# A change to a kernel

A Trainium2 kernel in raw Bass. Each change is traced through the code before it is run; then its result is given, and at the end why.

## The inputs

The reference program's inputs, by name, type and shape:

~~~text
x: float32 [3125, 128]
src: int32 [50000]
dst: int32 [50000]
edge_attr_4: float32 [50000, 4]
L0_gnn_enc_W: float32 [4, 128]
L0_gnn_enc_b: float32 [128]
L0_gnn_eW1: float32 [384, 256]
L0_gnn_eb1: float32 [256]
L0_gnn_eW2: float32 [256, 128]
L0_gnn_eb2: float32 [128]
L0_gnn_eg: float32 [128]
L0_gnn_ebeta: float32 [128]
L0_gnn_nW1: float32 [256, 256]
L0_gnn_nb1: float32 [256]
L0_gnn_nW2: float32 [256, 128]
L0_gnn_nb2: float32 [128]
L0_gnn_ng: float32 [128]
L0_gnn_nbeta: float32 [128]
~~~

## The kernel

This version passes the check below. Parts that the changes do not touch are left out, as marked.

~~~python
from contextlib import ExitStack
import concourse.bass as bass
from concourse import mybir
F32, F16, F8, I32 = mybir.dt.float32, mybir.dt.float16, mybir.dt.float8e4, mybir.dt.int32
ALU = mybir.AluOpType
ACT = mybir.ActivationFunctionType
AX = mybir.AxisListType
ds = bass.ds
P = 128
N, E = 3125, 50000
D, H, RAW, STEPS, EPS = 128, 256, 4, 4, 1e-5
TPG = 4
GE = TPG * P
G1 = -(-E // GE)
NT = -(-N // P)
NPAD = NT * P
G2 = (E + NT * (GE - 1)) // GE
G2 += G2 % 2
LAST = E - (G1 - 1) * GE
CH = 5
NCH = NT // CH
CW = CH * P
EP, EC = 125, 400
# ... lines 24 to 26 left out
HOLD = 2
R12 = 12
# ... lines 29 to 41 stand in the diff
def build_program(nc, attr_t, x_in, src_in, dst_in, attr_in, enc_W, enc_b, eW1, eb1, eW2, eb2, eg, ebeta,
                  nW1, nb1, nW2, nb2, ng, nbeta, out):
    ctx = ExitStack()
    with ctx:
        def sb(name, shape, dt):
            return ctx.enter_context(nc.sbuf_tensor(name, shape, dt))
# ... lines 48 to 57 left out
        attr16 = dram("attr16", [3, RAW * E], F16)
        records = dram("records", [G2 * GE, 8], I32)
        agg_deg = sb("agg_deg", [P, 2, NPAD], F32)
        agg, degree = agg_deg[:, 0, :], agg_deg[:, 1, :]
        x0_all = sb("x0_all", [P, NT, D], F32)
        x_all = sb("x_all", [P, NT, D], F32)
        xT_all = sb("xT_all", [P, NPAD], F32)
        idx_all = sb("idx_all", [P, G2, TPG], I32)
        rel_all = sb("rel_all", [P, TPG, P], F32)
        win = sb("win", [1, P], I32)
        half_win = sb("half_win", [1, 2, P], I32)
        half_low = sb("half_low", [P, 2], F32)
        half_wide = sb("half_wide", [P, 2], F32)
# ... lines 71 to 76 stand in the diff
        w2_hi = sb("w2_hi", [P, 2, D], F16)
        w2_lo = sb("w2_lo", [P, 2, D], F16)
        v_bias = sb("v_bias", [P, GE], F16)
        g_row = sb("g_row", [P, D], F32)
        v_row = sb("v_row", [P, D], F32)
        v_mean = sb("v_mean", [P, 1], F32)
        nw1 = sb("nw1", [P, 2, H], F32)
        nw2 = sb("nw2", [P, 2, D], F32)
        w_pq = sb("w_pq", [P, 2, H], F32)
        nb1_col = sb("nb1_col", [P, 2], F32)
        u_bias = sb("u_bias", [P, D], F16)
        ng_row = sb("ng_row", [P, D], F32)
        nbeta_row = sb("nbeta_row", [P, D], F32)
        p_bias = sb("p_bias", [P, H], F16)
        p_bias32 = sb("p_bias32", [1, H], F32)
        beta_w1 = sb("beta_w1", [1, H], F32)
# ... lines 93 to 99 left out
        enc_bd = sb("enc_bd", [TPG * RAW + 1, TPG, D], F32)
        enc16 = sb("enc16", [3 * 32, TPG * D], F16)
# ... lines 102 to 106 left out
        def take(words, dt=F32):
            a = cut[0]
            cut[0] += words
            assert cut[0] <= ARENA, cut[0]
            v = arena[:, a:a + words]
            return v if dt == F32 else v.bitcast(dt)
# ... lines 113 to 120 left out
        rows = [take(TPG * H, F16).rearrange("p (t c) -> p t c", t=TPG) for _ in range(R)]
# ... lines 122 to 141 left out
        bag = take(CH * 2).rearrange("p (t s) -> p t s", t=CH)
        vf = take(CH)
# ... lines 144 to 149 stand in the diff
        hN = [take(2 * CW).rearrange("p (k e) -> p k e", k=2) for _ in range(2)]
        sqn = [take(CW) for _ in range(2)]
# ... lines 152 to 165 left out
        cut[0] = SCRATCH
        d_grp = take(GE)
        s_grp = take(GE)
# ... lines 169 to 177 stand in the diff
        def gtake(words, dt=F32):
            a = gcut[0]
# ... lines 180 to 192 left out
        g_ones = gtake(EC)
        g_cnt = gtake(NT)
# ... lines 195 to 197 left out
        g_tri = gtake(P)
# ... lines 199 to 204 left out
        attr_32 = xT_all[0:EP, 0:AW]
        attr_hi = xT_all[0:EP, AW:AW + AW // 2].bitcast(F16)
        attr_lo = xT_all[0:EP, AW + AW // 2:2 * AW].bitcast(F16)
        psum = ctx.enter_context(nc.psum_tensor("psum", [P, 8, 512], F32))
# ... lines 209 to 215 left out
        def nothing(*unused):
# ... lines 217 to 224 left out
        SU = Sems("setup")
        GS = Sems("general")
        Z = Sems("init")
        ES = Sems("edge")
        ND = Sems("node")
        fenced = sem("fenced")
        phase = sem("phase")
# ... lines 232 to 236 left out
        def newton(dve, v, y, tmp, chain, base, a=0, b=NEWTON_OPS):
            for n in range(a, min(b, NEWTON_OPS)):
# ... lines 239 to 254 left out
                else:
                    x = dve.scalar_tensor_tensor(y, tmp, 1.5 * ROOT_C2, y, ALU.add, ALU.mult)
                x.then_inc(chain, 1)
        def setup_sp(sp):
# ... lines 259 to 319 stand in the diff
            sp.wait_ge(GS("fill"), 1)
            rows_a = records.rearrange("(a b) w -> a (b w)", b=8)
            for a in range(0, G2 * GE // 8, P):
                n = min(P, G2 * GE // 8 - a)
                sp.dma_start(rows_a[a:a + n, :], g_fill[0:n, :]).then_inc(GS("filled"), 16)
            sp.wait_ge(GS("filled"), 16 * len(range(0, G2 * GE // 8, P)))
            sp.sem_inc(GS("ready"), 1)
            sp.wait_ge(GS("sorted"), 1)
            sp.dma_start(g_all, records.rearrange("(g e) w -> g e w", e=GE)).then_inc(GS("back"), 16)
# ... lines 329 to 338 stand in the diff
                      allow_small_or_imprecise_dtypes=True).then_inc(SU("const"), 1)
            pool.iota(part_int[:, :], pattern=[[0, 1]], base=0, channel_multiplier=1).then_inc(SU("const"), 1)
            pool.iota(node_iota[:, :], pattern=[[1, P]], base=0, channel_multiplier=0,
                      allow_small_or_imprecise_dtypes=True).then_inc(SU("const"), 1)
# ... lines 343 to 355 stand in the diff
            pool.tensor_scalar(enc_sign[:, 1:2], enc_sign[:, 0:1], -2.0, 1.0, ALU.mult, ALU.add).then_inc(SU("split"), 1)
            pool.wait_ge(SU("w"), NW)
            pool.tensor_copy(enc14[:, :], enc32[:, :]).then_inc(SU("split"), 1)
            pool.wait_ge(SU("split"), 5)
            pool.tensor_scalar(enc14[:, :], enc14[:, :], enc_sign[:, 1:2], None, ALU.mult).then_inc(SU("split"), 1)
            pool.wait_ge(SU("split"), 6)
            pool.tensor_scalar(enc32[:, :], enc32[:, :], enc_sign[:, 0:1], None, ALU.mult).then_inc(SU("split"), 1)
# ... lines 363 to 368 stand in the diff
                               base=-1, pattern=[[1, P]], channel_multiplier=-1).then_inc(GS("tri"), 1)
            pool.wait_ge(GS("pos"), 1)
            pool.wait_ge(GS("ready"), 1)
            def column_pair(j):
                for k in range(2):
                    if later(j):
                        pool.wait_ge(GS(f"put{k}"), 16 * j)
                    pool.tensor_copy(g_stage[k], g_rec[:, ds(2 * j + k, 1), :].rearrange("p a w -> p (a w)")).then_inc(GS("staged"), 1)
                    pool.tensor_copy(g_spos[k], g_pos[:, ds(2 * j + k, 1)]).then_inc(GS("staged"), 1)
                    pool.wait_ge(GS("staged"), 4 * j + 2 * k + 2)
                    fence(pool)
                    pool.indirect_dma_start(out=records, out_offset=bass.IndirectOffsetOnAxis(ap=g_spos[k][0:EP, :], axis=0),
                                            in_=g_stage[k][0:EP, :], in_offset=None).then_inc(GS(f"put{k}"), 16)
            column_pair(0)
            with pool.Fori(1, EC // 2) as j:
                column_pair(j)
            for k in range(2):
                pool.wait_ge(GS(f"put{k}"), 16 * (EC // 2))
            pool.sem_inc(GS("sorted"), 1)
        def setup_dve(dve):
            chain = SU("dve")
            n = [0]
            def done(i):
                i.then_inc(chain, 1)
# ... lines 393 to 410 stand in the diff
            done(dve.tensor_reduce(red[0:G1, 10:11], d_grp[0:G1, 0:HALF_E], AX.X, ALU.max))
            done(dve.tensor_reduce(red[0:G1, 11:12], d_grp[0:G1, HALF_E:LAST], AX.X, ALU.max))
            done(dve.tensor_reduce(red[0:G1 - 1, 2:3], d_grp[0:G1 - 1, LAST:GE], AX.X, ALU.max))
# ... lines 414 to 423 left out
            done(dve.scalar_tensor_tensor(red[0:G1, 12:13], part_iota[0:G1, :], float(G1 - LAG - 4), red[0:G1, 12:13], ALU.is_ge, ALU.mult))
            done(dve.tensor_tensor(red[0:G1, 3:4], red[0:G1, 3:4], red[0:G1, 12:13], ALU.max))
            dve.sem_inc(SU("width"), 1)
# ... lines 427 to 445 stand in the diff
            done2(dve.tensor_scalar(red[:, 0:1], red[:, 0:1], float(N - P), None, ALU.min))
            done2(dve.tensor_reduce(half_low[:, :], d_grp.rearrange("g (h e) -> g h e", h=2), AX.X, ALU.min))
            done2(dve.tensor_scalar(half_low[:, :], half_low[:, :], float(N - HALF_N), None, ALU.min))
            done2(dve.tensor_scalar(half_wide[:, :], half_low[:, :], red[:, 0:1], wide_col[:, :], ALU.subtract, ALU.mult))
            done2(dve.tensor_tensor(half_low[:, :], half_low[:, :], half_wide[:, :], ALU.subtract))
            for h in range(2):
                i = dve.tensor_scalar(rel16[:, h * HALF_E:(h + 1) * HALF_E], d_grp[:, h * HALF_E:(h + 1) * HALF_E],
                                      half_low[:, h:h + 1], 255.0, ALU.subtract, ALU.min)
            i.then_inc(SU("rel"), 1)
# ... lines 455 to 508 stand in the diff
            done(dve.tensor_tensor(d_row[:, :], p_bias32[:, :], p_bias[0:1, :], ALU.subtract))
            done(dve.tensor_copy(p_bias[32:33, :], d_row[:, :]))
        def general_dve(dve):
            c = GS("dve")
            n = [0]
            def done(i):
                i.then_inc(c, 1)
                n[0] += 1
                dve.wait_ge(c, n[0])
# ... lines 518 to 537 left out
            dve.sem_inc(GS("counts"), 1)
# ... lines 539 to 546 left out
            for b in range(NT):
                done(dve.tensor_scalar(g_mask[0:EP, :], g_q[0:EP, :], float(b), g_off[0:EP, b:b + 1], ALU.is_equal, ALU.mult))
                done(dve.tensor_tensor(g_acc[0:EP, :], g_acc[0:EP, :], g_mask[0:EP, :], ALU.add))
            dve.tensor_scalar(g_pos[0:EP, :], g_acc[0:EP, :], -1.0, None, ALU.add).then_inc(GS("pos"), 1)
            dve.wait_ge(GS("back"), 16)
# ... lines 552 to 585 stand in the diff
            U = R
            def __init__(self, S, lo, hi):
# ... lines 588 to 606 left out
        class Init:
# ... lines 608 to 610 left out
            def count(self, g):
# ... lines 612 to 614 left out
            def sp(self, sp):
                S, here, count, ring = self.S, self.here, self.count, self.ring
                def load(g):
                    if g not in here:
                        return
                    k = g % R
                    if g - R in here:
                        sp.wait_ge(S("oht"), count(g - R))
                        sp.wait_ge(S("atT"), count(g - R))
                    sp.dma_start(at_in[k][:, 0:TPG * RAW].rearrange("p (t w) -> p t w", t=TPG),
                                 attr_p[g * GE:(g + 1) * GE, :].rearrange("(t p) w -> p t w", t=TPG)).then_inc(S(f"at{k}"), 16)
                    sp.dma_start(rel_b[k], rel_rows[g:g + 1, :].rearrange("a e -> (a e)").partition_broadcast(P)).then_inc(S(f"rb{k}"), 16)
# ... lines 627 to 658 left out
            def pe(self, pe):
                S, here, count, ring = self.S, self.here, self.count, self.ring
# ... lines 661 to 675 left out
                def counts(g):
# ... lines 677 to 711 left out
            def act(self, act):
                S, here, count, ring = self.S, self.here, self.count, self.ring
# ... lines 714 to 814 left out
        I1, I2 = Init(Z, 0, G1, True), Init(Z, G1, G2, False)
# ... lines 816 to 839 left out
                def load(g):
                    if g not in here:
                        return
                    k, k8 = g % R, g % R8
                    if g - R8 in here:
                        sp.wait_ge(S("new"), c(g - R8))
                        sp.wait_ge(S("transposed"), c(g - R8))
                    sp.dma_start(st_in[k8].rearrange("p k e -> p (k e)"), state[g, :, :]).then_inc(S(f"st{k8}"), 16)
                    if g - R in here:
                        sp.wait_ge(S("h"), c(g - R))
                    sp.dma_start(oht[k].bitcast(F32), matrices[g, :, GE // 4:GE // 2]).then_inc(S(f"q{k}"), 16)
                    w = sp.value_load(win[0:1, g:g + 1], min_val=0, max_val=N - P)
                    for part in range(2):
                        sp.dma_start(q_win[k][:, part * H:(part + 1) * H],
                                     q_table[ds(w, P), part * H:(part + 1) * H]).then_inc(S(f"q{k}"), 16)
# ... lines 855 to 1128 left out
        class Fast:
# ... lines 1130 to 1141 left out
            def input_loads(self, sp):
                def load(n):
                    k = n % R
                    if n >= R:
                        sp.wait_ge(Z("oht"), n - R + 1)
                        sp.wait_ge(Z("encm"), n - R + 1)
                    count = min(GE, E - n * GE)
                    sp.dma_start(at14[k][1:KA - 1, 0:count],
                                 attr16.rearrange("k (a e) -> (k a) e", a=RAW)[:, n * GE:n * GE + count]).then_inc(Z(f"at{k}"), 16)
                    sp.dma_start(rel_w[k], rel_rows[n:n + 1, :].rearrange("a e -> (a e)").partition_broadcast(P)).then_inc(Z(f"rb{k}"), 16)
                return load
            def begin_sp(self, sp):
                load = self.input_loads(sp)
# ... lines 1155 to 1157 left out
                for t in range(NT):
                    sp.wait_ge(Z("tab_lo"), t + 1)
                    sp.dma_start(node_tables[:, t * P:(t + 1) * P, :].rearrange("k n e -> n k e"),
# ... lines 1161 to 1172 stand in the diff
                    if n >= 4:
                        pe.wait_ge(self.S("gu"), n - 3)
# ... lines 1175 to 1177 left out
            def begin_pe(self, pe):
# ... lines 1179 to 1187 left out
                def project(t):
# ... lines 1189 to 1191 left out
                    pe.matmul(psum[:, t % R, :], xT_all[:, t * P:(t + 1) * P], w_pq[:, :, :].rearrange("p k h -> p (k h)"),
                              start=True, stop=False, skip_group_check=True)
# ... lines 1194 to 1201 stand in the diff
                        turn(t // TPG + 2)
                    if t in (2, 8):
                        encode((2, 8).index(t))
            def encode_acts(self, act):
                def silu(n):
# ... lines 1207 to 1211 left out
                    act.activation(e0f[n % 2], self.encoded(n), ACT.Silu).then_inc(Z("enc"), 1)
                def high(n):
                    if n >= G1:
                        return
                    act.wait_ge(Z("enc"), n + 1)
# ... lines 1217 to 1220 left out
            def begin_act(self, act):
                def turned(q):
                    first, last = q * TPG, min((q + 1) * TPG, NT)
                    if first >= NT:
                        return
# ... lines 1226 to 1231 stand in the diff
                    act.wait_ge(Z("tab_pq"), t + 1)
                    if t >= R:
# ... lines 1234 to 1241 left out
            def first_matrices(self, dve):
                def matrices_of(n):
# ... lines 1244 to 1251 left out
                    dve.tensor_tensor(oh[n % R12].rearrange("p (t n) -> p t n", t=TPG),
                                      node_iota[:, :].unsqueeze(1).to_broadcast([P, TPG, P]),
                                      rel_all[:, :, n:n + 1].to_broadcast([P, TPG, P]), ALU.is_equal, saturate=False).then_inc(Z("oh"), 1)
                def low(n):
# ... lines 1256 to 1258 left out
                    dve.scalar_tensor_tensor(turned_in[n % RE][:, 1, :], e0f[n % 2], 1.0, turned_in[n % RE][:, 0, :],
                                             ALU.mult, ALU.subtract).then_inc(Z("lo"), 1)
                return matrices_of, low
            def begin_dve(self, dve):
                matrices_of, low = self.first_matrices(dve)
                for k in range(R):
# ... lines 1265 to 1274 stand in the diff
                load_inputs = self.input_loads(sp)
                def store_matrices(n):
# ... lines 1277 to 1319 left out
            def pool(self, pool, s):
                S = self.S
                if s:
# ... lines 1323 to 1328 stand in the diff
                    if n >= R:
                        pool.wait_ge(S("src"), n - R + 1)
                    for t in range(TPG):
# ... lines 1332 to 1336 left out
                        ).then_inc(S(f"rows{n % R}"), 16)
            def pe(self, pe, s, node):
                S = self.S
                first, last = s * G1, (s + 1) * G1 - 1
                def hidden(n):
# ... lines 1342 to 1368 left out
                    for half in range(2):
                        cols = slice(half * D, (half + 1) * D)
# ... lines 1371 to 1429 left out
                encode = self.encodes(pe) if s == 0 else nothing
                if s:
# ... lines 1432 to 1437 stand in the diff
                    turn(n + 1)
                    if n > first:
# ... lines 1440 to 1694 left out
        S1, S2 = Edge(ES, 0, G1, G2), Edge(ES, G1, G2, G2)
        F1 = Fast(ES)
        HALF = CW // 2
# ... lines 1698 to 1704 left out
        class Node:
# ... lines 1706 to 1745 left out
            def pe_parts(self, pe, s):
# ... lines 1747 to 1772 left out
                def tables(c):
# ... lines 1774 to 1786 left out
                    for t in range(CH):
# ... lines 1788 to 1792 left out
                        cols = slice(c * CW + t * P, c * CW + (t + 1) * P)
# ... lines 1794 to 1798 left out
            def act_parts(self, act, s):
                S = self.S
                def hidden(c):
# ... lines 1802 to 1806 left out
                    for j, (half, m) in enumerate(QUARTERS):
                        act.wait_ge(S("hid"), 4 * a + j + 1)
                        act.activation(hN[c % 2][:, m, half * HALF:(half + 1) * HALF], ps_n(c, j), ACT.Silu,
                                       bias=nb1_col[:, m:m + 1]).then_inc(S("act1"), 1)
# ... lines 1811 to 1836 left out
                def normalise(c):
# ... lines 1838 to 1842 left out
                    for t in range(CH):
                        x = act.activation(xf[c % 2][:, t, :], x_all[:, c * CH + t, :], ACT.Identity,
                                           bias=nmf[c % 2][:, t:t + 1], scale=nvf[c % 2][:, t:t + 1])
# ... lines 1846 to 1880 left out
                    def done(n, x):
                        x.then_inc(S("final"), 1)
                        dve.wait_ge(S("final"), steps + n)
# ... lines 1884 to 1905 left out
            def dve(self, dve, s):
# ... lines 1907 to 1913 left out
                        last_norm(c)
                for t in range(CH):
# ... lines 1916 to 1922 stand in the diff
                eng.nop()
                otherwise()
        def step_bias(dve, s, seed=True, seeds=1):
            k = SU("bias")
            dve.tensor_tensor(beta_sum[:, :], beta_sum[:, :], beta_col[:, :], ALU.add).then_inc(k, 1)
            dve.tensor_tensor(p_bias32[:, :], p_bias32[:, :], beta_w1[:, :], ALU.add).then_inc(k, 1)
            dve.wait_ge(k, s * 5 + 2)
            n = [s * 5 + 2]
            def done(i):
                i.then_inc(k, 1)
                n[0] = n[0] + 1
                dve.wait_ge(k, n[0])
            pair_p_bias(done, dve)
# ... lines 1936 to 1942 stand in the diff
                begin(eng, s)
                edges(eng, s)
                end_phase()
                eng.wait_ge(phase, 3 + 3 * s + 1)
                fence(eng)
                edges_extra(eng, s)
                end_phase()
                eng.wait_ge(phase, 3 + 3 * s + 2)
# ... lines 1951 to 1956 stand in the diff
            init_extra(eng)
            end_phase()
            if looped:
                with eng.Fori(0, STEPS - 1) as s:
                    step(s, node)
            else:
                for s in range(STEPS - 1):
                    step(s, node)
            step(STEPS - 1, last_node)
# ... lines 1966 to 1968 left out
        def _(sp):
# ... lines 1970 to 1999 stand in the diff
                F1.begin_act(act)
# ... lines 2001 to 2017 stand in the diff
def kernel(**inputs):
# ... lines 2019 to 2029 left out
    attr_t = _np.ascontiguousarray(_np.asarray(inputs["edge_attr_4"]).T)
# ... lines 2031 to 2035 left out
~~~

## The check

Each version is built for the chip and then run in the instruction-level simulator with its race detector on. The run must end, and the outputs must be finite and agree with the reference within bounds. A version can fail by a data race, a semaphore race, a deadlock, NaN or inf, wrong values, a read of memory that it has not written, or a refusal by the build. The simulator fills memory that was never written with NaN and refuses most reads of bytes that still belong to an earlier tile.

## Change 1, to the kernel above

~~~diff
--- before.py
+++ after.py
@@ -29,13 +29,16 @@
 LAG = 4
 KA = 3 * RAW + 2
 AW = RAW * E // EP
+EVEN = 16
+PARTS = ((0, EP // EVEN * EVEN), (EP // EVEN * EVEN, EP))
+WHOLE = (G1 - 1) // EVEN * EVEN
 EARLY = 4
 SHIFTS = (16, 24, 32, 40, 48)
 HALF_N = P // 2
 HALF_E = GE // 2
 SORT = 15616
 SCRATCH = SORT + GE * 12
-ARENA = SCRATCH + 5440
+ARENA = SCRATCH + 6400
 RSQRT_SEED = float(0x5F3759DF)
 ROOT_C0, ROOT_C1, ROOT_C2 = 1.87661616, -1.25213599, 0.37552002
 NEWTON_OPS = 9
@@ -71,6 +74,7 @@
         wide_col = sb("wide_col", [P, 1], F32)
         part_cmp = sb("part_cmp", [P, 1], F32)
         part_int = sb("part_int", [P, 1], I32)
+        part_half = sb("part_half", [P, 1], I32)
         flag = sb("flag", [1, 1], I32)
         w1_hi = sb("w1_hi", [P, H], F16)
         w1_lo = sb("w1_lo", [P, H], F16)
@@ -144,6 +148,9 @@
         nvf = [take(CH) for _ in range(2)]
         nmf = [take(CH) for _ in range(2)]
         ntf = take(CH)
+        tmpw = take(GE)
+        tmpv = take(GE)
+        red = take(16)
         cut[0] = 0
         pq = [take(2 * H, F16).rearrange("p (k s e) -> p k s e", s=2, k=2) for _ in range(CH)]
         cut[0] = rows_at
@@ -169,9 +176,6 @@
         d_int = take(GE, I32)
         s_int = take(GE, I32)
         rel16 = take(GE // 2, F16)
-        tmpw = take(GE)
-        tmpv = take(GE)
-        red = take(16)
         cut[0] = 0
         gp = arena[:, 0:SORT]
         gcut = [0]
@@ -259,61 +263,45 @@
             def load(dst, src, name="w"):
                 sp.dma_start(dst, src).then_inc(SU(name), 16)
             sp.wait_ge(SU("pads"), 2)
-            load(d_int[0:G1 - 1, :], dst_in[0:(G1 - 1) * GE].rearrange("(g e) -> g e", e=GE), "dst")
-            load(d_int[G1 - 1:G1, 0:LAST], dst_in[(G1 - 1) * GE:E].rearrange("(g e) -> g e", g=1), "dst")
-            load(s_int[0:G1 - 1, :], src_in[0:(G1 - 1) * GE].rearrange("(g e) -> g e", e=GE), "src")
-            load(s_int[G1 - 1:G1, 0:LAST], src_in[(G1 - 1) * GE:E].rearrange("(g e) -> g e", g=1), "src")
-            load(attr_32, attr_t.rearrange("a e -> (a e)").rearrange("(p c) -> p c", p=EP), "attr")
-            load(w_pq[:, 0, :], eW1[D:2 * D, :], "w")
-            load(w_pq[:, 1, :], eW1[2 * D:3 * D, :], "w")
-            load(tmpw[:, 0:H], eW1[0:D, :], "w")
-            load(tmpv[:, 0:2 * D].rearrange("p (k f) -> p k f", k=2), eW2.rearrange("(k p) f -> p k f", k=2), "w")
-            load(nw1[:, :, :], nW1.rearrange("(k p) f -> p k f", k=2), "w")
-            load(nw2[:, :, :], nW2.rearrange("(k p) f -> p k f", k=2), "w")
-            load(g_row[:, :], eg.partition_broadcast(P), "w")
-            load(v_row[:, :], eb2.partition_broadcast(P), "w")
-            load(ng_row[:, :], ng.partition_broadcast(P), "w")
-            load(nbeta_row[:, :], nbeta.partition_broadcast(P), "w")
-            for k in range(2):
-                load(nb1_col[:, k:k + 1], nb1[k * P:(k + 1) * P].rearrange("(p a) -> p a", a=1), "w")
+            for tile, edges, name in ((d_int, dst_in, "dst"), (s_int, src_in, "src")):
+                for a, b in ((0, WHOLE), (WHOLE, G1 - 1)):
+                    load(tile[a:b, :], edges[a * GE:b * GE].rearrange("(g e) -> g e", e=GE), name)
+                load(tile[G1 - 1:G1, 0:LAST], edges[(G1 - 1) * GE:E].rearrange("(g e) -> g e", g=1), name)
+            flat = attr_t.rearrange("a e -> (a e)").rearrange("(p c) -> p c", p=EP)
+            for a, b in PARTS:
+                load(attr_32[a:b, :], flat[a:b, :], "attr")
+            load(p_bias32[:, :], eb1.rearrange("(a f) -> a f", a=1), "w")
             load(beta_col[:, :], ebeta.rearrange("(p a) -> p a", a=1), "w")
             for row in (0, KA - 1):
                 load(enc32[row:row + 1, :], enc_b.rearrange("(a f) -> a f", a=1), "w")
             for part in range(3):
                 load(enc32[1 + part * RAW:1 + (part + 1) * RAW, :], enc_W, "w")
-            load(p_bias32[:, :], eb1.rearrange("(a f) -> a f", a=1), "w")
+            load(tmpv[:, 0:2 * D].rearrange("p (k f) -> p k f", k=2), eW2.rearrange("(k p) f -> p k f", k=2), "w")
+            load(nw1[:, :, :], nW1.rearrange("(k p) f -> p k f", k=2), "w")
+            load(nw2[:, :, :], nW2.rearrange("(k p) f -> p k f", k=2), "w")
+            load(g_row[:, :], eg.partition_broadcast(P), "w")
+            load(ng_row[:, :], ng.partition_broadcast(P), "w")
+            load(nbeta_row[:, :], nbeta.partition_broadcast(P), "w")
+            for k in range(2):
+                load(nb1_col[:, k:k + 1], nb1[k * P:(k + 1) * P].rearrange("(p a) -> p a", a=1), "w")
             load(tmpv[0:1, 2 * D:3 * D], eb2.rearrange("(a f) -> a f", a=1), "w")
             load(tmpv[0:1, 3 * D:4 * D], nb2.rearrange("(a f) -> a f", a=1), "w")
-            sp.wait_ge(SU("zeroed"), 1)
-            for t in range(TPG):
-                load(enc_bd[t * RAW:(t + 1) * RAW, t, :], enc_W, "w")
-                load(enc_bd[TPG * RAW:TPG * RAW + 1, t, :], enc_b.rearrange("(a f) -> a f", a=1), "w")
-            sp.wait_ge(SU("xzero"), 1)
-            whole = N // P
-            for t in range(0, whole, 4):
-                load(x0_all[:, t:t + 4, :], x_in[t * P:(t + 4) * P, :].rearrange("(t p) f -> p t f", p=P), "x")
-            load(x0_all[0:N - whole * P, whole, :], x_in[whole * P:N, :], "x")
-            sp.wait_ge(SU("flag"), 1)
-            with sp.If(sp.value_load(flag[0:1, 0:1], min_val=0, max_val=1) > 0):
-                general_sp(sp)
-            with sp.Else():
-                sp.nop()
+            for part, count, rows in ((0, 1, attr_hi), (2, 1, attr_hi), (1, 2, attr_lo)):
+                sp.wait_ge(SU("split"), count)
+                for a, b in PARTS:
+                    sp.dma_start(attr16[part:part + 1, :].rearrange("a (p c) -> p (a c)", p=EP)[a:b, :], rows[a:b, :]).then_inc(SU("attr"), 16)
+        def group_sp(sp):
             sp.wait_ge(SU("rel"), 1)
             sp.dma_start(rel_rows[:, :], rel16[0:G2, :]).then_inc(SU("relrow"), 16)
-            sp.wait_ge(SU("split"), 1)
-            for part in (0, 2):
-                sp.dma_start(attr16[part:part + 1, :].rearrange("a (p c) -> p (a c)", p=EP), attr_hi).then_inc(SU("attr"), 16)
-            sp.wait_ge(SU("split"), 2)
-            sp.dma_start(attr16[1:2, :].rearrange("a (p c) -> p (a c)", p=EP), attr_lo).then_inc(SU("attr"), 16)
-            sp.wait_ge(SU("attr"), 64)
             sp.wait_ge(SU("relrow"), 16)
-            sp.wait_ge(SU("cols"), 4)
-            sp.wait_ge(SU("weights"), 1)
-            sp.wait_ge(SU("split"), 8)
-            sp.wait_ge(SU("xcopy"), 1)
-            sp.sem_inc(phase, 1)
-        NW = 16 * (21 + 2 * TPG)
+            sp.wait_ge(SU("attr"), 16 * 4 * len(PARTS))
+        NW = 16 * 20
+        NX = 16 * (N // P // 4 + 1)
         def general_sp(sp):
+            sp.wait_ge(GS("zeroed"), 1)
+            for t in range(TPG):
+                sp.dma_start(enc_bd[t * RAW:(t + 1) * RAW, t, :], enc_W).then_inc(GS("enc"), 16)
+                sp.dma_start(enc_bd[TPG * RAW:TPG * RAW + 1, t, :], enc_b.rearrange("(a f) -> a f", a=1)).then_inc(GS("enc"), 16)
             sp.dma_start(g_dst[0:EP, :], dst_in.rearrange("(p e) -> p e", p=EP)).then_inc(GS("in"), 16)
             sp.dma_start(g_src[0:EP, :], src_in.rearrange("(p e) -> p e", p=EP)).then_inc(GS("in"), 16)
             sp.dma_start(g_attr[0:EP, :, :], attr_in.rearrange("(p e) w -> p e w", p=EP).bitcast(I32)).then_inc(GS("in"), 16)
@@ -329,10 +317,17 @@
             sp.wait_ge(GS("attr"), 1)
             sp.dma_start(attr_p.rearrange("(g e) w -> g e w", e=GE).bitcast(I32), g_attr2).then_inc(GS("attr_out"), 16)
             sp.wait_ge(GS("attr_out"), 16)
+            group_sp(sp)
+            sp.wait_ge(SU("cols"), 4)
+            sp.wait_ge(SU("x"), NX)
+            sp.wait_ge(SU("w"), NW)
+            sp.wait_ge(GS("weights"), 1)
+            sp.wait_ge(SU("split"), 8)
+            sp.wait_ge(SU("xcopy"), 1)
+            sp.sem_inc(phase, 1)
         def setup_pool(pool):
             pool.memset(d_int[:, :], 1 << 20).then_inc(SU("pads"), 1)
             pool.memset(s_int[:, :], 0).then_inc(SU("pads"), 1)
-            pool.memset(enc_bd[:, :, :], 0.0).then_inc(SU("zeroed"), 1)
             pool.memset(ones16[:, :], 1.0).then_inc(SU("const"), 1)
             pool.memset(ident32[:, :], 0.0).then_inc(SU("ident"), 1)
             pool.iota(part_iota[:, :], pattern=[[0, 1]], base=0, channel_multiplier=1,
@@ -343,13 +338,9 @@
             pool.wait_ge(SU("ident"), 1)
             pool.affine_select(out=ident32[:, :], in_=ident32[:, :], compare_op=ALU.not_equal, fill=1.0,
                                base=0, pattern=[[-1, P]], channel_multiplier=1).then_inc(SU("ident"), 1)
+            pool.memset(agg_deg[:, :, :], 0.0).then_inc(SU("pads"), 1)
             pool.wait_ge(SU("split"), 1)
             pool.tensor_tensor(attr_lo, attr_32, attr_hi, ALU.subtract).then_inc(SU("split"), 1)
-            pool.wait_ge(SU("flag"), 1)
-            with pool.If(pool.value_load(flag[0:1, 0:1], min_val=0, max_val=1) > 0):
-                general_pool(pool)
-            with pool.Else():
-                pool.nop()
             pool.wait_ge(SU("const"), 4)
             pool.tensor_scalar(enc_sign[:, 0:1], part_iota[0:KA, :], float(2 * RAW + 1), None, ALU.is_ge).then_inc(SU("split"), 1)
             pool.wait_ge(SU("split"), 3)
@@ -363,6 +354,7 @@
             pool.wait_ge(SU("split"), 7)
             pool.tensor_tensor(enc14[:, :], enc14[:, :], enc32[:, :], ALU.add).then_inc(SU("split"), 1)
         def general_pool(pool):
+            pool.memset(enc_bd[:, :, :], 0.0).then_inc(GS("zeroed"), 1)
             pool.memset(g_tri[:, :], 1.0).then_inc(GS("tri"), 1)
             pool.wait_ge(GS("tri"), 1)
             pool.affine_select(out=g_tri[:, :], in_=g_tri[:, :], compare_op=ALU.is_ge, fill=0.0,
@@ -393,18 +385,18 @@
                 n[0] += 1
                 dve.wait_ge(chain, n[0])
             done(dve.memset(red, 0.0))
+            done(dve.memset(wide_col[:, :], 0.0))
+            dve.memset(x0_all[:, N // P, :], 0.0).then_inc(SU("xzero"), 1)
             done(dve.memset(p_bias[:, :], 0.0))
             done(dve.memset(v_bias[:, :], 0.0))
             done(dve.memset(u_bias[:, :], 0.0))
-            done(dve.memset(agg_deg[:, :, :], 0.0))
-            dve.memset(x0_all[:, N // P, :], 0.0).then_inc(SU("xzero"), 1)
-            done(dve.memset(rel_all[:, :, :], 0.0))
             done(dve.memset(beta_sum[:, :], 0.0))
-            done(dve.memset(wide_col[:, :], 0.0))
-            dve.wait_ge(SU("dst"), 32)
+            dve.wait_ge(SU("const"), 4)
+            done(dve.tensor_scalar(part_half[:, :], part_int[:, :], 1, None, ALU.logical_shift_right))
+            done(dve.tensor_copy(part_cmp[:, :], part_half[:, :]))
             dve.wait_ge(SU("ident"), 2)
-            dve.wait_ge(SU("const"), 4)
             done(dve.tensor_copy(ident16[:, :], ident32[:, :]))
+            dve.wait_ge(SU("dst"), 48)
             done(dve.tensor_copy(d_grp, d_int))
             done(dve.tensor_reduce(red[:, 0:1], d_grp, AX.X, ALU.min))
             done(dve.tensor_scalar(red[:, 0:1], red[:, 0:1], float(N - P), None, ALU.min))
@@ -427,19 +419,15 @@
             dve.wait_ge(SU("widthT"), 1)
             done(dve.tensor_reduce(red[0:1, 4:5], psum[0:1, 0, 0:G1], AX.X, ALU.max))
             dve.tensor_scalar(flag[0:1, 0:1], red[0:1, 4:5], float(HALF_N - 1), None, ALU.is_gt).then_inc(SU("flag"), 1)
-            dve.wait_ge(SU("flag"), 1)
-            with dve.If(dve.value_load(flag[0:1, 0:1], min_val=0, max_val=1) > 0):
-                general_dve(dve)
-            with dve.Else():
-                dve.nop()
+        def group_dve(dve):
             c2 = SU("dve2")
             m = [0]
             def done2(i):
                 i.then_inc(c2, 1)
                 m[0] += 1
                 dve.wait_ge(c2, m[0])
-            dve.wait_ge(SU("src"), 32)
-            dve.wait_ge(SU("const"), 4)
+            dve.wait_ge(SU("src"), 48)
+            done2(dve.memset(rel_all[:, :, :], 0.0))
             done2(dve.tensor_copy(d_grp, d_int))
             done2(dve.tensor_copy(s_grp, s_int))
             done2(dve.tensor_reduce(red[:, 0:1], d_grp, AX.X, ALU.min))
@@ -455,54 +443,57 @@
             dve.wait_ge(SU("rel"), 1)
             done2(dve.tensor_scalar(d_grp, d_grp, red[:, 0:1], 255.0, ALU.subtract, ALU.min))
             dve.sem_inc(SU("grp"), 1)
-            done2(dve.tensor_scalar(part_int[:, :], part_int[:, :], 1, None, ALU.logical_shift_right))
-            done2(dve.tensor_copy(part_cmp[:, :], part_int[:, :]))
             done2(dve.tensor_scalar(half_wide[:, 0:1], part_iota[:, :], part_cmp[:, :], wide_col[:, :], ALU.subtract, ALU.mult))
             done2(dve.tensor_tensor(part_cmp[:, :], part_cmp[:, :], half_wide[:, 0:1], ALU.add))
-            dve.wait_ge(SU("relT"), 1)
+            dve.wait_ge(SU("w"), NW)
+            pair_p_bias(done2, dve)
+            dve.wait_ge(SU("betaw"), 1)
+            done2(dve.tensor_copy(beta_w1[:, :], psum[0:1, 1, 0:H]))
+            dve.sem_inc(SU("p_bias"), 1)
+            dve.wait_ge(SU("groupT"), 1)
             dve.tensor_copy(rel_all[:, :, 0:G2], psum[:, 2, :].rearrange("p (t g) -> p t g", t=TPG)[:, :, 0:G2]).then_inc(SU("cols"), 1)
-            dve.wait_ge(SU("srcT"), 1)
+            dve.wait_ge(SU("groupT"), 2)
             dve.tensor_copy(idx_all[:, :, :].rearrange("p g t -> p t g"),
                             psum[:, 3, :].rearrange("p (t g) -> p t g", t=TPG)[:, :, 0:G2]).then_inc(SU("cols"), 1)
-            dve.wait_ge(SU("winT"), 1)
+            dve.wait_ge(SU("groupT"), 3)
             dve.tensor_copy(win[0:1, 0:G2], psum[0:1, 0, 128:128 + G2]).then_inc(SU("cols"), 1)
             dve.tensor_scalar(half_win[0:1, :, 0:G2], psum[0:1, 0, 2 * P:4 * P].rearrange("a (h g) -> a h g", h=2)[:, :, 0:G2], 2.0, None, ALU.mult).then_inc(SU("cols"), 1)
-            dve.wait_ge(SU("w"), NW)
-            done(dve.tensor_copy(w1_hi[:, :], tmpw[:, 0:H]))
-            done(dve.tensor_tensor(w1_lo[:, :], tmpw[:, 0:H], w1_hi[:, :], ALU.subtract))
-            w2 = tmpv[:, 0:2 * D].rearrange("p (k f) -> p k f", k=2)
+        def weight_parts(dve):
+            chain = SU("weights")
+            n = [0]
+            def done(i):
+                i.then_inc(chain, 1)
+                n[0] += 1
+                dve.wait_ge(chain, n[0])
             def centre(w, cols):
                 done(dve.tensor_reduce(cols, w, AX.X, ALU.add))
                 done(dve.tensor_scalar(cols, cols, -1.0 / D, None, ALU.mult))
-            enc = enc_bd[:, :, :].rearrange("a t f -> a (t f)")
-            rows17 = TPG * RAW + 1
-            done(dve.memset(enc16[:, :], 0.0))
-            for row in (0, 64):
-                done(dve.tensor_copy(enc16[row:row + rows17, :], enc))
-            done(dve.tensor_tensor(enc16[32:32 + rows17, :], enc, enc16[0:rows17, :], ALU.subtract))
-            centre(w2, red[:, 5:7])
-            for k in range(2):
-                done(dve.tensor_scalar(w2[:, k, :], w2[:, k, :], red[:, 5 + k:6 + k], None, ALU.add))
-            done(dve.tensor_copy(w2_hi[:, :, :], w2))
-            done(dve.tensor_tensor(w2_lo[:, :, :], w2, w2_hi[:, :, :], ALU.subtract))
-            centre(nw2[:, :, :], red[:, 7:9])
-            for k in range(2):
-                done(dve.tensor_scalar(nw2[:, k, :], nw2[:, k, :], red[:, 7 + k:8 + k], None, ALU.add))
-            centre(v_row[:, :], v_mean[:, :])
-            done(dve.tensor_scalar(v_row[:, :], v_row[:, :], v_mean[:, :], None, ALU.add))
-            for row, bias, reps in ((2, v_bias, TPG), (3, u_bias, 1)):
-                b = tmpv[0:1, row * D:(row + 1) * D]
-                centre(b, red[0:1, 9:10])
-                done(dve.tensor_scalar(b, b, red[0:1, 9:10], None, ALU.add))
-                for r in range(reps):
-                    done(dve.tensor_copy(bias[0:1, r * D:(r + 1) * D], b))
-                for r in range(reps):
+            def first_layer():
+                done(dve.tensor_copy(w1_hi[:, :], tmpw[:, 0:H]))
+                done(dve.tensor_tensor(w1_lo[:, :], tmpw[:, 0:H], w1_hi[:, :], ALU.subtract))
+            def second_layer():
+                w2 = tmpv[:, 0:2 * D].rearrange("p (k f) -> p k f", k=2)
+                centre(w2, red[:, 5:7])
+                for k in range(2):
+                    done(dve.tensor_scalar(w2[:, k, :], w2[:, k, :], red[:, 5 + k:6 + k], None, ALU.add))
+                done(dve.tensor_copy(w2_hi[:, :, :], w2))
+                done(dve.tensor_tensor(w2_lo[:, :, :], w2, w2_hi[:, :, :], ALU.subtract))
+            def node_layer():
+                centre(nw2[:, :, :], red[:, 7:9])
+                for k in range(2):
+                    done(dve.tensor_scalar(nw2[:, k, :], nw2[:, k, :], red[:, 7 + k:8 + k], None, ALU.add))
+            def biases():
+                for row, bias, reps in ((2, v_bias, TPG), (3, u_bias, 1)):
+                    b = tmpv[0:1, row * D:(row + 1) * D]
+                    centre(b, red[0:1, 9:10])
+                    done(dve.tensor_scalar(b, b, red[0:1, 9:10], None, ALU.add))
+                    all_b = b.unsqueeze(1).to_broadcast([1, reps, D])
+                    done(dve.tensor_copy(bias[0:1, 0:reps * D].rearrange("a (r f) -> a r f", r=reps), all_b))
                     done(dve.tensor_tensor(d_row[0:1, 0:D], b, bias[0:1, 0:D], ALU.subtract))
-                    done(dve.tensor_copy(bias[32:33, r * D:(r + 1) * D], d_row[0:1, 0:D]))
-            dve.wait_ge(SU("betaw"), 1)
-            done(dve.tensor_copy(beta_w1[:, :], psum[0:1, 1, 0:H]))
-            pair_p_bias(done, dve)
-            dve.sem_inc(SU("weights"), 1)
+                    all_d = d_row[0:1, 0:D].unsqueeze(1).to_broadcast([1, reps, D])
+                    done(dve.tensor_copy(bias[32:33, 0:reps * D].rearrange("a (r f) -> a r f", r=reps), all_d))
+            return first_layer, second_layer, node_layer, biases
+        W_OPS = 2 + 6 + 4 + 12
         d_row = sb("d_row", [1, H], F32)
         def pair_p_bias(done, dve):
             done(dve.tensor_copy(p_bias[0:1, :], p_bias32[:, :]))
@@ -552,34 +543,54 @@
             dve.tensor_copy(g_attr2, g_all[:, :, 2:2 + RAW]).then_inc(GS("attr"), 1)
             done(dve.tensor_copy(d_int[0:G2, :], g_all[:, :, 1:2].rearrange("p e w -> p (e w)")))
             done(dve.tensor_copy(s_int[0:G2, :], g_all[:, :, 0:1].rearrange("p e w -> p (e w)")))
+            group_dve(dve)
+            for part in weight_parts(dve):
+                part()
+            dve.wait_ge(GS("enc"), 16 * 2 * TPG)
+            enc = enc_bd[:, :, :].rearrange("a t f -> a (t f)")
+            rows17 = TPG * RAW + 1
+            done(dve.memset(enc16[:, :], 0.0))
+            for row in (0, 64):
+                done(dve.tensor_copy(enc16[row:row + rows17, :], enc))
+            done(dve.tensor_tensor(enc16[32:32 + rows17, :], enc, enc16[0:rows17, :], ALU.subtract))
+            dve.wait_ge(SU("pads"), 3)
+            dve.sem_inc(GS("weights"), 1)
         def setup_act(act):
-            act.wait_ge(SU("attr"), 16)
+            whole = N // P
+            for t in range(0, whole, 4):
+                act.dma_start(x0_all[:, t:t + 4, :], x_in[t * P:(t + 4) * P, :].rearrange("(t p) f -> p t f", p=P)).then_inc(SU("x"), 16)
+            act.wait_ge(SU("xzero"), 1)
+            act.dma_start(x0_all[0:N - whole * P, whole, :], x_in[whole * P:N, :]).then_inc(SU("x"), 16)
+            act.dma_start(w_pq[:, 0, :], eW1[D:2 * D, :]).then_inc(SU("w"), 16)
+            act.dma_start(w_pq[:, 1, :], eW1[2 * D:3 * D, :]).then_inc(SU("w"), 16)
+            act.dma_start(tmpw[:, 0:H], eW1[0:D, :]).then_inc(SU("w"), 16)
+            act.wait_ge(SU("attr"), 16 * len(PARTS))
             act.copy(attr_hi, attr_32).then_inc(SU("split"), 1)
-            act.wait_ge(SU("x"), 16 * (N // P // 4 + 1))
+            act.wait_ge(SU("x"), NX)
             act.copy(x_all[:, :, :], x0_all[:, :, :]).then_inc(SU("xcopy"), 1)
         def setup_pe(pe):
             pe.wait_ge(SU("ident"), 2)
             pe.wait_ge(SU("width"), 1)
             pe.transpose(psum[0:1, 0, 0:P], red[:, 3:4], ident32[:, :]).then_inc(SU("widthT"), 1)
             pe.wait_ge(SU("flag"), 1)
-            with pe.If(pe.value_load(flag[0:1, 0:1], min_val=0, max_val=1) > 0):
-                pe.wait_ge(GS("counts"), 1)
-                pe.wait_ge(GS("tri"), 2)
-                pe.matmul(psum[:, 0, 0:NT], g_tri[0:EP, :], g_cnt[0:EP, :], start=True, stop=True)
-                pe.matmul(psum[0:EP, 1, 0:NT], g_ones[0:EP, 0:EP], g_cnt[0:EP, :], start=True, stop=True).then_inc(GS("sums"), 1)
-            with pe.Else():
-                pe.nop()
+        def general_pe(pe):
+            pe.wait_ge(GS("counts"), 1)
+            pe.wait_ge(GS("tri"), 2)
+            pe.matmul(psum[:, 0, 0:NT], g_tri[0:EP, :], g_cnt[0:EP, :], start=True, stop=True)
+            pe.matmul(psum[0:EP, 1, 0:NT], g_ones[0:EP, 0:EP], g_cnt[0:EP, :], start=True, stop=True).then_inc(GS("sums"), 1)
+            group_pe(pe)
+        def group_pe(pe):
             pe.wait_ge(SU("grp"), 1)
             for t in range(TPG):
                 i = pe.transpose(psum[:, 2, t * P:(t + 1) * P], d_grp[:, t * P:(t + 1) * P], ident32[:, :])
-            i.then_inc(SU("relT"), 1)
+            i.then_inc(SU("groupT"), 1)
             for t in range(TPG):
                 i = pe.transpose(psum[:, 3, t * P:(t + 1) * P], s_grp[:, t * P:(t + 1) * P], ident32[:, :])
-            i.then_inc(SU("srcT"), 1)
+            i.then_inc(SU("groupT"), 1)
             pe.transpose(psum[0:1, 0, P:2 * P], red[:, 0:1], ident32[:, :])
             for h in range(2):
                 i = pe.transpose(psum[0:1, 0, (2 + h) * P:(3 + h) * P], half_low[:, h:h + 1], ident32[:, :])
-            i.then_inc(SU("winT"), 1)
+            i.then_inc(SU("groupT"), 1)
             pe.wait_ge(SU("w"), NW)
             pe.matmul(psum[0:1, 1, 0:H], beta_col[:, :], tmpw[:, 0:H], start=True, stop=True).then_inc(SU("betaw"), 1)
         class Groups:
@@ -1161,12 +1172,15 @@
                                  pq[t % R].rearrange("p k s e -> p k (s e)")).then_inc(Z(f"tab{t % R}"), 16)
                 for k in range(R):
                     sp.wait_ge(Z(f"tab{k}"), 16 * len(range(k, NT, R)))
+                sp.wait_ge(SU("cols"), 4)
             def encoded(self, n):
                 return ps_v(n % 2) if n >= 2 else psum[:, 7, :]
             def encodes(self, pe):
                 def encode(n):
                     if n >= G1:
                         return
+                    if n == 0:
+                        pe.wait_ge(SU("split"), 8)
                     pe.wait_ge(Z(f"at{n % R}"), 16 * self.ring(n))
                     if n == 1:
                         pe.wait_ge(Z("enc"), n)
@@ -1194,8 +1208,12 @@
                     pe.matmul(psum[:, t % R, 0:H], ones16[:, :], p_bias[:, :], start=False, stop=True,
                               skip_group_check=True).then_inc(Z("tab_pq"), 1)
                 encode = self.encodes(pe)
+                pe.wait_ge(SU("xcopy"), 1)
                 turn(0)
                 turn(1)
+                pe.wait_ge(SU("const"), 4)
+                pe.wait_ge(SU("p_bias"), 1)
+                pe.wait_ge(SU("cols"), 4)
                 for t in range(NT):
                     project(t)
                     if t % TPG == 0:
@@ -1226,6 +1244,8 @@
                     act.wait_ge(Z("tab_turn"), q + 1)
                     act.copy(xT_all[:, first * P:last * P], psum[:, 4 + q % 3, 0:(last - first) * P]).then_inc(Z("tab_xT"), 1)
                 silu, high = self.encode_acts(act)
+                act.wait_ge(SU("split"), 2)
+                act.wait_ge(SU("attr"), 16 * 4 * len(PARTS))
                 turned(0)
                 turned(1)
                 for t in range(NT):
@@ -1265,10 +1285,20 @@
                     dve.memset(at14[k][0:KA, :], 1.0).then_inc(Z("one"), 1)
                 matrices_of(0)
                 matrices_of(1)
+                dve.wait_ge(SU("pads"), 3)
+                first_layer, second_layer, node_layer, biases = weight_parts(dve)
                 for t in range(NT):
                     dve.wait_ge(Z("tab_hi"), t + 1)
                     dve.tensor_tensor(pq[t % R][:, :, 1, :], psum[:, t % R, :].rearrange("p (k h) -> p k h", k=2),
                                       pq[t % R][:, :, 0, :], ALU.subtract).then_inc(Z("tab_lo"), 1)
+                    if t == 4:
+                        first_layer()
+                    if t == 8:
+                        second_layer()
+                    if t == 13:
+                        node_layer()
+                    if t == 17:
+                        biases()
                 low(0)
             def sp(self, sp, s, node):
                 S = self.S
@@ -1323,6 +1353,7 @@
                     for t in range(CH):
                         pool.wait_ge(ND(f"tab{t}"), 16 * NCH * s)
                 else:
+                    pool.wait_ge(SU("cols"), 4)
                     for k in range(R):
                         pool.wait_ge(Z(f"tab{k}"), 16 * len(range(k, NT, R)))
                 for n in range(s * G1, (s + 1) * G1):
@@ -1432,6 +1463,7 @@
                     pe.wait_ge(ND("plo"), NT * s)
                 else:
                     pe.wait_ge(Z("tab_lo"), NT)
+                    pe.wait_ge(SU("weights"), W_OPS)
                 turn(first)
                 for n in range(first, last + 1):
                     hidden(n)
@@ -1916,7 +1948,8 @@
                     low(NCH - 1, t)
         node_mid = Node(ND, True, True, False)
         node_end = Node(ND, True, False, True)
-        def general_or_not(eng, then, otherwise=lambda: None):
+        def general_or_not(eng, then, otherwise):
+            eng.wait_ge(SU("flag"), 1)
             with eng.If(eng.value_load(flag[0:1, 0:1], min_val=0, max_val=1) > 0):
                 then()
             with eng.Else():
@@ -1936,7 +1969,7 @@
             if seed:
                 dve.tensor_scalar(agg[:, :], degree[:, :], beta_sum[:, :], None, ALU.mult).then_inc(SU("seeded"), 1)
                 dve.wait_ge(SU("seeded"), s + seeds)
-        def general_steps(eng, first_init, init_extra, begin, edges, edges_extra, node, last_node, end_phase, looped):
+        def general_steps(eng, presort, first_init, init_extra, begin, edges, edges_extra, node, last_node, end_phase, looped):
             def step(s, node):
                 eng.wait_ge(phase, 3 + 3 * s)
                 fence(eng)
@@ -1951,6 +1984,8 @@
                 fence(eng)
                 node(eng, s)
                 end_phase()
+            presort(eng)
+            eng.wait_ge(phase, 1)
             first_init(eng)
             end_phase()
             eng.wait_ge(phase, 2)
@@ -1970,30 +2005,29 @@
             def end_phase():
                 sp.sem_inc(phase, 1)
             def fast():
+                group_sp(sp)
                 F1.begin_sp(sp)
                 for s in range(STEPS):
                     F1.sp(sp, s, node_of(s).sp)
             setup_sp(sp)
-            sp.wait_ge(phase, 1)
-            general_or_not(sp, lambda: general_steps(sp, I1.sp, I2.sp, nothing, S1.sp, S2.sp, node_mid.sp, node_end.sp, end_phase, False), fast)
+            general_or_not(sp, lambda: general_steps(sp, general_sp, I1.sp, I2.sp, nothing, S1.sp, S2.sp, node_mid.sp, node_end.sp, end_phase, False), fast)
         @block.gpsimd
         def _(pool):
             def fast():
                 for s in range(STEPS):
                     F1.pool(pool, s)
             setup_pool(pool)
-            pool.wait_ge(phase, 1)
-            general_or_not(pool, lambda: general_steps(pool, I1.pool, I2.pool, nothing, S1.pool, S2.pool, nothing, nothing, nothing, False), fast)
+            general_or_not(pool, lambda: general_steps(pool, general_pool, I1.pool, I2.pool, nothing, S1.pool, S2.pool, nothing, nothing, nothing, False), fast)
         @block.vector
         def _(dve):
             def fast():
+                group_dve(dve)
                 F1.begin_dve(dve)
                 for s in range(STEPS):
                     step_bias(dve, s, seed=s > 0, seeds=NCH)
                     F1.dve(dve, s, node_of(s))
             setup_dve(dve)
-            dve.wait_ge(phase, 1)
-            general_or_not(dve, lambda: general_steps(dve, I1.dve, I2.dve, step_bias, S1.dve, S2.dve, node_mid.dve, node_end.dve, nothing, True), fast)
+            general_or_not(dve, lambda: general_steps(dve, general_dve, I1.dve, I2.dve, step_bias, S1.dve, S2.dve, node_mid.dve, node_end.dve, nothing, True), fast)
         @block.scalar
         def _(act):
             def fast():
@@ -2001,17 +2035,16 @@
                 for s in range(STEPS):
                     F1.act(act, s, node_of(s))
             setup_act(act)
-            act.wait_ge(phase, 1)
-            general_or_not(act, lambda: general_steps(act, I1.act, I2.act, nothing, S1.act, S2.act, node_mid.act, node_end.act, nothing, True), fast)
+            general_or_not(act, lambda: general_steps(act, nothing, I1.act, I2.act, nothing, S1.act, S2.act, node_mid.act, node_end.act, nothing, True), fast)
         @block.tensor
         def _(pe):
             def fast():
+                group_pe(pe)
                 F1.begin_pe(pe)
                 for s in range(STEPS):
                     F1.pe(pe, s, node_of(s))
             setup_pe(pe)
-            pe.wait_ge(phase, 1)
-            general_or_not(pe, lambda: general_steps(pe, I1.pe, I2.pe, nothing, S1.pe, S2.pe, node_mid.pe, node_end.pe, nothing, True), fast)
+            general_or_not(pe, lambda: general_steps(pe, general_pe, I1.pe, I2.pe, nothing, S1.pe, S2.pe, node_mid.pe, node_end.pe, nothing, True), fast)
 _INS = ['x', 'src', 'dst', 'edge_attr_4', 'L0_gnn_enc_W', 'L0_gnn_enc_b', 'L0_gnn_eW1', 'L0_gnn_eb1',
         'L0_gnn_eW2', 'L0_gnn_eb2', 'L0_gnn_eg', 'L0_gnn_ebeta', 'L0_gnn_nW1', 'L0_gnn_nb1', 'L0_gnn_nW2',
         'L0_gnn_nb2', 'L0_gnn_ng', 'L0_gnn_nbeta']
~~~

### Trace

1. Hunks in order.
 - Constants: `EVEN`, `PARTS`, `WHOLE`; `ARENA` grows by 960 words; new `part_half`.
 - `tmpw`, `tmpv`, `red` move from the SCRATCH list to just after `ntf`.
 - `setup_sp`: loads split and reordered; the `v_row` load, the `enc_bd` loads and the final waits with `sem_inc(phase)` leave. `NW` changes and `NX` is new.
 - `general_sp`: gains the `enc_bd` loads, `group_sp` and the phase signal.
 - `setup_pool` and `general_pool`: `agg_deg` memset arrives, `enc_bd` memset moves.
 - `setup_dve`: memsets reordered and `part_half` filled; the rest becomes `group_dve` and `weight_parts`.
 - `setup_act`: issues x and three weight loads. `setup_pe`: splits into `general_pe` and `group_pe`.
 - `Fast`: new waits in `begin_sp`, `encode`, `begin_pe`, `begin_act`, `begin_dve`, `pool`, `pe`.
 - Dispatch: every engine waits for `flag`; the common `wait_ge(phase, 1)` before the fast path leaves.

2. Load counts. G1 = 98, so WHOLE = 97//16*16 = 96 and the index loads cover rows 0..95, row 96 and row 97: 3 x 16 = 48, matching `wait_ge(SU("dst"), 48)` and the src wait. PARTS is (0,112),(112,125), so `attr` reaches 32 from the loads, which `act.wait_ge(SU("attr"), 16 * len(PARTS))` asks for. The six stores follow `split`, itself behind that wait, and bring it to 128 = 16*4*2. No store can meet the early wait.

3. `NW` = 16*20. On SP: `p_bias32`, `beta_col`, two plus three `enc32`, eW2, nw1, nw2, `g_row`, `ng_row`, `nbeta_row`, two `nb1_col`, two `tmpv` rows, making 17. On ACT: two `w_pq` and `tmpw`, making 20. x: six four-tile loads plus the tail give 7, and NX = 112. The tail waits for `xzero`. These counts agree.

4. Does `xT_all`, which holds the attributes, get overwritten early? `begin_act` waits `split` 2 (`attr_lo` written) and `attr` 128 (all stores landed) before `turned(0)` writes it. Closed.

5. PSUM banks. `group_pe` writes banks 2, 3, 0 and 1; DVE copies bank 1 before `sem_inc(SU("p_bias"))` and banks 2, 3, 0 under `cols`. `begin_pe` waits `p_bias` 1 and `cols` 4 before `project(0)` reuses bank 0. The first turns read `x_all` after `xcopy` and, by the ACT copy `psum[:, 4 + q % 3, ...]`, use banks from 4 up. DVE waits `betaw` before `groupT`, but PE needs nothing from DVE between those signals, so there is no cycle.

6. `W_OPS`: `first_layer` 2; `second_layer` 2+2+2 = 6; `node_layer` 2+2 = 4; `biases` 6 per row, 12. The total of 24 is reached by `t == 17` in the table loop, before PE needs it at its first edge. The broadcast copies have shape [1, reps, D] with reps 4 and 1, inside `v_bias` (512) and `u_bias` (128); a step of 0 on a source is only a repeated read. Closed.

7. Order of `agg_deg`: the Pool memset is the third `pads` increment and `begin_dve` waits `pads` 3. SP's wait for 2 is met by the two earlier memsets on that engine. `part_half` is I32 with a shift, then copied to `part_cmp` behind a `done`. `const` has four increments, and both new waits ask for 4.

8. `v_row` is neither loaded nor centred now. Any reader lies in omitted lines, so nothing can be concluded. The arena positions of `at14`, `oh` and `rel_w` against `d_grp` and `rel16` are omitted too, as is the base for `ntf`; the space sum cannot be formed.

9. Which waits left with the common `phase` wait? SP formerly waited `cols` 4, `weights`, `split` 8 and `xcopy` and then raised phase; every engine, DVE included, waited for it. In the fast path each consumer needs a replacement:
 - Pool reading `idx_all` has `wait_ge(SU("cols"), 4)`.
 - SP reading `half_win` has `cols` 4 at the end of `begin_sp`.
 - PE has `cols` 4, `p_bias`, `const` and, in `encode(0)`, `split` 8.
 - ACT has `split` and `attr`.
 - DVE has `pads` 3, placed after `matrices_of(1)`.

10. What of the DVE's own reader of `rel_all`? The writer is in `group_dve`: `dve.tensor_copy(rel_all[:, :, 0:G2], psum[:, 2, :]...).then_inc(SU("cols"), 1)`. It is not wrapped in `done2`, so DVE does not wait on it. Next on DVE: `wait_ge(SU("groupT"), 2)`, the `idx_all` copy, `wait_ge(SU("groupT"), 3)`, and the `win` and `half_win` copies, ending `cols` at 4.
 `fast()` then calls `F1.begin_dve(dve)`: R memsets of `at14` raising `Z("one")`, then `matrices_of(0)`, whose `tensor_tensor` reads `rel_all[:, :, n:n + 1]` with n = 0, then n = 1.

11. Does any wait between those two points cover the copy? `groupT` is raised by PE, and its transposes are issued without waiting for the `rel_all` copy; reaching 2 or 3 says nothing of that DVE write. No printed DVE line waits `cols`, and `pads` 3 comes from Pool, after both reads. The earlier version was covered because DVE waited `phase` 1, which SP raised only after `cols` 4.
 Is program order on DVE enough? The Trainium skill's VectorE page says the DRAIN between operations does not make a same-engine read-after-write safe, and that a compiler treats such a pair as needing a semaphore. It also reports that one intervening operation removed the stale read on the chip, so silicon might deliver right values here. A race detector that goes by semaphores still sees an unordered write and read. The kernel's style agrees: `done`, `done2` and `wait_ge(SU("rel"), 1)` wait on DVE's own results. Eight lines of `matrices_of` are omitted and unaltered by the diff; the printed lines give no ordering.

12. The general path: DVE runs `general_dve`, then `eng.wait_ge(phase, 1)`, which SP raises after `cols` 4, so its reads of `rel_all` stay ordered. Only the fast path loses the edge, and it does so on every schedule.

13. Weighing: counts, banks, weights and the attribute overlay close. The `rel_all` write on DVE followed by the read in `matrices_of(0)` has no printed semaphore between them. It arises at the start of the fast path, ahead of any consumer of its values. The forecast is a data race on `rel_all`; the remaining doubt is whether omitted lines, or the detector's treatment of one in-order engine, supply the order.

Verdict before the run: it fails with a data race (chance of passing: 30 in 100).

### Result

The version passed the check. It also gave the right result on a Trainium2 chip.

## Why change 1 passed

A near version failed with a data race:

~~~text
RaceCondition: Single-core race (core 0)
WRITE(xT_all) without proper synchronization with prior op READ(xT_all) which is Pool instruction #15, but this WRITE is only synchronized with Pool instructions through #13.
Prior Instruction I-31939 :  PL TensorTensor wait:S[setup_split]>=1 out=[dt.float16@xT_all_set+4800:[[6400, 125], [1, 1600]]] in=[dt.float32@xT_all_set:[[3200, 125], [1, 1600]], dt.float16@xT_all_set+3200:[[6400, 125], [1, 1600]]] op=AluOpType.subtract  update:S[setup_split]++1
Current Instruction I-75760 : ACT TensorCopy wait:S[init_tab_turn]>=1 out=[dt.float32@xT_all_set:[[3200, 128], [1, 512]]] in=[dt.float32@psum_set+2048:[[4096, 128], [1, 512]]]  update:S[init_tab_xT]++1
~~~

From that version to this one:

~~~diff
--- before.py
+++ after.py
@@ -1245,4 +1245,6 @@
                     act.copy(xT_all[:, first * P:last * P], psum[:, 4 + q % 3, 0:(last - first) * P]).then_inc(Z("tab_xT"), 1)
                 silu, high = self.encode_acts(act)
+                act.wait_ge(SU("split"), 2)
+                act.wait_ge(SU("attr"), 16 * 4 * len(PARTS))
                 turned(0)
                 turned(1)
~~~

`xT_all` is the weakest place. Its first columns hold the loaded attributes: `attr_32 = xT_all[0:EP, 0:AW]`, with AW = 4*50000/125 = 1600. Pool reads them in `pool.tensor_tensor(attr_lo, attr_32, attr_hi, ALU.subtract)`, and SP's stores read the halves behind them. In `begin_act`, `turned(0)` then writes columns 0 to 511.

Before the change SP waited for `split` and `attr` before `sem_inc(phase, 1)`, and ACT waited for `phase`. The fast path loses that wait. Two added lines replace it: `act.wait_ge(SU("split"), 2)` for Pool's subtraction and `act.wait_ge(SU("attr"), 16 * 4 * len(PARTS))` for two loads and six stores, 16*8 = 128.

The near version lacks exactly these lines. Its message names the pair: I-31939, Pool's subtraction reading 1600 columns, and I-75760, ACT's copy writing 512 of them, waiting only on `init_tab_turn`. ACT was ordered with Pool only through #13, and the read is #15. The message does not name the stores, and the second line was not run alone. The rule, from the message, is that a reuse must be ordered after the old readers.

The trace in hindsight. Steps 11 to 13 went wrong on one point; step 10's reading of the printed lines and step 12's account of the general path stand. They treated the copy into `rel_all[:, :, 0:G2]` and the read in `matrices_of(0)` as a race, and step 12 said it arises "on every schedule". That was assumed from printed lines alone, although step 11 noted eight unprinted lines directly before the read, and that the cited page reports one intervening DVE operation removes the stale read. The printed code has more than one between them: the `idx_all`, `win` and `half_win` copies, then `R` memsets in `begin_dve`. By that measurement the chip risk was weak. The pass shows the detector did not object; whether an unprinted wait or its treatment of one queue explains that is not settled. The passing version keeps this pair.

Step 4 found the place the near version broke and closed it with the right waits, but did not name Pool's read of `attr_32`. The recounted totals hold: 48, 128, 20 loads, 112 and 24.

To carry over. When a change removes a common phase wait, list every reader of a buffer that is reused under another name and find the new wait on the engine that overwrites it.
